# A change to a kernel

A Trainium2 kernel in raw Bass. Each change is traced through the code before it is run; then its result is given, and at the end why.

## The inputs

From the reference program:

~~~python
kernel_name = 'mk_early_fusion_d1_tok_img1024_r4_c33859'
~~~

The reference program's inputs, by name, type and shape:

~~~text
x: float32 [8, 64, 256, 4]
txt: float32 [8, 128, 256]
L0_tok_Wq_w: float32 [64, 64]
L0_tok_Wq_b: float32 [64]
L0_tok_Wk_w: float32 [64, 64]
L0_tok_Wk_b: float32 [64]
L0_tok_Wv_w: float32 [64, 64]
L0_tok_Wv_b: float32 [64]
L0_tok_w_bias: float32 [256, 256]
L0_tok_out_w: float32 [256, 256]
L0_tok_out_b: float32 [256]
L0_tok_ln_g: float32 [256]
L0_tok_ln_b: float32 [256]
L0_tok_local_mask: bool [256, 256]
L0_attn_W_in: float32 [256, 1024]
L0_attn_conv_w: float32 [512, 4]
L0_attn_conv_b: float32 [512]
L0_attn_W_x: float32 [512, 48]
L0_attn_W_dt: float32 [16, 512]
L0_attn_b_dt: float32 [512]
L0_attn_A_log: float32 [512, 16]
L0_attn_D: float32 [512]
L0_attn_W_out: float32 [512, 256]
L0_attn_gamma: float32 [256]
L0_attn_beta: float32 [256]
L0_ffn_norm_w: float32 [256]
L0_ffn_w_macro: float32 [4, 256]
L0_ffn_w_micro: float32 [4, 2, 256]
L0_ffn_w1: float32 [8, 512, 256]
L0_ffn_w2: float32 [8, 256, 512]
~~~

## The kernel

This version passes the check below. Parts that the changes do not touch are left out, as marked.

~~~python
from contextlib import ExitStack
import concourse.bass as bass
from concourse import mybir
F32 = mybir.dt.float32
BF16 = mybir.dt.bfloat16
F16 = mybir.dt.float16
I32 = mybir.dt.int32
ACT = mybir.ActivationFunctionType
ALU = mybir.AluOpType
AX = mybir.AxisListType.X
P = 128
B, F, L, H = 8, 64, 256, 4
LT = 128
D = H * F
T = L + LT
TB = T // P
LB = L // P
KB = D // P
DIN = 2 * D
M = DIN // P
S = 16
R = D // 16
TAPS = 4
G, EPG = 4, 2
E = G * EPG
FF = 512
FB = FF // P
LOOPS = 2
NX = LOOPS * E
LOG = G + E
W_TOP = 2.0 ** 14
LN_EPS, RMS_EPS, TOP_EPS = 1e-5, 1e-6, 1e-9
# ... lines 33 to 69 stand in the diff
        def sb(name, shape, dt=F32):
            return ctx.enter_context(nc.sbuf_tensor(name, shape, dt))
        def pb(name, shape):
            return ctx.enter_context(nc.psum_tensor(name, shape, F32))
        sems = {}
        def sem(name):
            sems[name] = ctx.enter_context(nc.semaphore(name))
            return sems[name]
        W1 = sb("W1", [P, 2, E, KB, FF], F16)
        W2 = sb("W2", [P, E, FB, D])
        WIN = sb("WIN", [P, KB, 2 * DIN])
        WX = sb("WX", [P, M, P])
        WDT = sb("WDT", [R, DIN])
        WOUT = sb("WOUT", [P, M, D])
        OW = sb("OW", [P, KB, D])
        WQ = sb("WQ", [F + 1, 4 * F])
        EWT = sb("EWT", [P, LB, L])
        ROW = sb("ROW", [P, len(ROWS), D])
        CHAN = sb("CHAN", [P, M, CH])
# ... lines 89 to 93 left out
        WSCALE = sb("WSCALE", [P, KB])
# ... lines 95 to 100 left out
        X = sb("X", [F + 1, H, L])
        YTT = sb("YTT", [P, KB, L])
        H1 = sb("H1", [P, TB, D])
        X2 = sb("X2", [P, TB, D])
        X2T = sb("X2T", [P, KB, T])
        STAT = sb("STAT", [P, TB, 6])
        MV = sb("MV", [P, TB, 2])
        VE = sb("VE", [P, TB])
        RSTD = sb("RSTD", [P, TB])
        U = sb("U", [P, M, T])
        SZ = sb("SZ", [P, M, T])
        DT = sb("DT", [R, T])
        BC3 = sb("BC3", [P, T], BF16)
        DEL = sb("DEL", [P, M, T])
        DU = sb("DU", [P, M, T])
        Y = sb("Y", [P, M, T])
        DA = sb("DA", [P, 2, M, T])
        DB = sb("DB", [P, M, T])
        HS = sb("HS", [P, M, T])
        HC = sb("HC", [P, 2, M, T])
        XB, EX, CONV = DB, HS, HS
        OPE, LNO = HC[:, 0], HC[:, 1]
        scratch = HC[:, :, :, :].rearrange("p a m t -> p (a m t)")
        EK = scratch[:, 0:1024].rearrange("p (b n) -> p b n", b=LB)
        SG = scratch[:, 1024:1536].rearrange("p (b n) -> p b n", b=LB)
        RES = scratch[:, 1536:2048].rearrange("p (b n) -> p b n", b=LB)
# ... lines 127 to 132 left out
        Z = sb("Z", [P, TB, D])
        ZN = sb("ZN", [P, TB, D])
        OUT = scratch[:, 0:TB * D].rearrange("p (b n) -> p b n", b=TB)
        ZNT = sb("ZNT", [P, LOOPS, 2, KB, T], F16)
        HH = sb("HH", [P, 2, FB, T])
        STAGE = HH[:, :, :, :].rearrange("p a f t -> p (a f t)").rearrange("p (s k n) -> p s k n", s=3, k=KB)
        SS = sb("SS", [P, TB])
        SSE = sb("SSE", [P, TB])
# ... lines 141 to 147 left out
        TOP = sb("TOP", [P, 6, TB, G])
        TS = sb("TS", [P, 2, TB])
        YS = sb("YS", [P, TB, D])
        COMB = sb("COMB", [P, LOOPS, TB, E])
        HP = pb("HP", [P, 2, 512])
        YP = pb("YP", [P, 2, 512])
# ... lines 154 to 162 stand in the diff
        prepared = ctx.enter_context(nc.semaphore("prepared"))
        prep_chain = ctx.enter_context(nc.semaphore("prep_chain"))
        arrived = ctx.enter_context(nc.semaphore("arrived"))
# ... lines 166 to 171 stand in the diff
        proj_done = sem("proj_done")
        q_exped = sem("q_exped")
        k_exped = sem("k_exped")
        kv_made = sem("kv_made")
        res_made = sem("res_made")
# ... lines 177 to 184 left out
        var4, rstd4 = sem("var4"), sem("rstd4")
        h1_scaled = sem("h1_scaled")
        h1_made = sem("h1_made")
        x2_made = sem("x2_made")
# ... lines 189 to 194 stand in the diff
        dbc_done = sem("dbc_done")
        dt_copied = sem("dt_copied")
        bc_split = sem("bc_split")
        delta_done = sem("delta_done")
        xb_made = sem("xb_made")
# ... lines 200 to 208 left out
        hc_made = sem("hc_made")
        y_summed = sem("y_summed")
# ... lines 211 to 217 stand in the diff
        zn_turned = [sem(f"zn_turned{j}") for j in range(LOOPS)]
        znt_high = [sem(f"znt_high{j}") for j in range(LOOPS)]
        znt_low = [sem(f"znt_low{j}") for j in range(LOOPS)]
        logits_done = [sem(f"logits_done{j}") for j in range(LOOPS)]
# ... lines 222 to 233 stand in the diff
        y_scaled = sem("y_scaled")
        y_added = sem("y_added")
        out_made = sem("out_made")
        stored = sem("stored")
        first, last = min(s.num for s in sems.values()), max(s.num for s in sems.values())
# ... lines 239 to 251 left out
        def _(sp):
            loads = [(WQ[:, :], w_qkv), (EWT[:, :, :], w_bias_t), (OW[:, :, :], out_w),
                     (ROW[:, :, :], rows), (IDENT[:, :], ident), (WIN[:, :, :], w_in),
                     (CHAN[:, :, :], chan), (WX[:, :, :], w_x), (WDT[:, :], w_dt), (WOUT[:, :, :], w_out),
# ... lines 256 to 282 stand in the diff
                            oi = out[i - 1].rearrange("(b p) d -> p b d", p=P)
                        else:
                            oi = out[bass.ds(i - 1, 1), :, :].rearrange("a (b p) d -> p (a b) d", p=P)
                        eng.dma_start(oi, OUT[:, :, :]).then_inc(stored, 16)
                        eng.wait_ge(stored, 16)
            def meet_sp(eng, i):
                turn = i + 1 if isinstance(i, int) else eng.snap(i + 1)
                eng.sem_inc(arrived, 1)
                eng.wait_ge(go, turn)
                eng.sem_inc(sp_seen, 1)
            run(sp, emit, meet_sp)
# ... lines 294 to 324 stand in the diff
                        pe.wait_ge(q_exped, LB)
                        for tb in range(LB):
                            for s in range(LB):
                                mm = mix_matmul(MP[:, tb, :], EWT[:, s, tb * P:(tb + 1) * P], EK[:, s, :], s, LB)
                            mm.then_inc(mixed, 1)
# ... lines 330 to 336 left out
                    elif stage == "mix_out":
# ... lines 338 to 342 left out
                        mm.then_inc(out_projected, 1)
                    elif stage == "turn_x2":
                        pe.wait_ge(x2_made, 1)
                        for kb in range(KB):
                            for tb in range(TB):
# ... lines 348 to 379 stand in the diff
                        mix_matmul(MP[:, k % 2, 0:T], PICK[:, k:k + 1].to_broadcast([P, P]), BC3[:, :], 0, 1)
                        if k >= 2:
                            pe.wait_ge(hc_made, k - 1)
                        mix_matmul(MP[:, 2 + k % 2, 0:T], PICK[:, S + k:S + k + 1].to_broadcast([P, P]), BC3[:, :], 0, 1)\
                            .then_inc(bc_cast, 1)
                    elif stage == "mamba_out":
                        pe.wait_ge(y_gated, 1)
                        for tb in range(TB):
                            for m in range(M):
                                mm = mix_matmul(MP[:, tb // 2, (tb % 2) * D:(tb % 2 + 1) * D],
                                                Y[:, m, tb * P:(tb + 1) * P], WOUT[:, m, :], m, M)
# ... lines 391 to 403 stand in the diff
                                for j, (a, b) in enumerate(((0, 0), (0, 1), (1, 0))):
                                    mm = mix_matmul(LGP[k][:, tb * LOG:(tb + 1) * LOG],
                                                    ZNT[:, k, a, kb, tb * P:(tb + 1) * P],
# ... lines 407 to 426 stand in the diff
            act.wait_ge(weights_in, 16 * 14)
            act.wait_ge(prep_chain, 1)
            nc.scalar.activation(EWT[:, :, :], EWT[:, :, :], ACT.Exp).then_inc(prepared, 1)
            nc.scalar.activation(CHAN[:, :, C_A:], CHAN[:, :, C_A:], ACT.Exp).then_inc(prep_chain, 1)
            act.wait_ge(prep_chain, 2)
# ... lines 432 to 446 stand in the diff
                                             ACT.Copy).then_inc(ytt_copied, 1)
# ... lines 448 to 461 stand in the diff
                    elif stage == "delta":
# ... lines 463 to 474 stand in the diff
                        if k == 0:
                            act.wait_ge(del_made, 1)
                        if k >= 2:
                            act.wait_ge(scanned, k - 1)
                        for m in range(M):
                            ins = nc.scalar.activation(DA[:, k % 2, m, 1:], DEL[:, m, 1:], ACT.Exp,
# ... lines 481 to 513 stand in the diff
                        act.wait_ge(w1_in[(E + k) % 3], 16 * ((E + k) // 3 + 1))
                        for kb in range(KB):
                            nc.scalar.activation(W1[:, 0, k, kb, :], STAGE[:, (E + k) % 3, kb, :], ACT.Copy,
                                                 scale=WSCALE[:, kb:kb + 1]).then_inc(w1_high, 1)
# ... lines 518 to 524 left out
        def _(dve):
# ... lines 526 to 537 left out
            def emit(dve, i, mamba, experts):
                count = [0]
                def link(ins):
                    count[0] += 1
                    ins.then_inc(v_chain, 1)
                    dve.wait_ge(v_chain, count[0])
# ... lines 544 to 557 left out
                def normalise(dst, src, blocks, rstd):
                    dve.wait_ge(rstd, 1)
                    for tb in range(blocks):
                        ins = v.tensor_scalar(dst[:, tb, :], src[:, tb, :], MV[:, tb, 0:1], RSTD[:, tb:tb + 1],
                                              ALU.subtract, ALU.mult)
                        if tb < blocks - 1:
# ... lines 564 to 572 stand in the diff
                def wide(ap):
# ... lines 574 to 589 stand in the diff
                        link(v.scalar_tensor_tensor(out=DD[:, :, :], in0=SG[:, :, :], scalar=1.0,
                                                    in1=MP[:, 0:LB, D:], op0=ALU.add, op1=ALU.mult))
                        link(v.reciprocal(DD[:, :, :], DD[:, :, :]))
                        v.tensor_tensor(YT[:, :, :], DD[:, :, :], MP[:, 0:LB, 0:D], ALU.mult).then_inc(yt_made, 1)
                    elif stage == "mix_out":
                        dve.wait_ge(out_projected, 1)
# ... lines 596 to 621 stand in the diff
                            a, b = 32 * q, 32 * q + 32
                            src = MP[a:b, 2, 0:T]
# ... lines 624 to 646 left out
                    elif stage == "scan":
# ... lines 648 to 657 left out
                        v.tensor_tensor_scan(wide(HS[:, :, :]), wide(DA[:, k % 2]), wide(DB[:, :, :]), 0.0,
                                             ALU.mult, ALU.add).then_inc(scanned, 1)
                        dve.wait_ge(scanned, k + 1)
                        if k >= 2:
                            dve.wait_ge(y_summed, k - 1)
                        v.tensor_tensor(HC[:, k % 2], HS[:, :, :],
# ... lines 664 to 670 stand in the diff
                                             MP[:, 0, :].rearrange("p (b n) -> p b n", b=2), ALU.add))
                        link(v.tensor_tensor(X2[:, 2, :], X2[:, 2, :], MP[:, 1, 0:D], ALU.add))
                        variance(X2, var3)
                        link(normalise(X2, X2, TB, rstd3))
                        link(v.tensor_tensor(X2[:, :, :], X2[:, :, :],
                                             ROW[:, 3:4, :].to_broadcast([P, TB, D]), ALU.mult))
                        link(v.tensor_tensor(X2[:, :, :], X2[:, :, :],
# ... lines 678 to 683 stand in the diff
                    elif stage == "w1_max":
                        dve.wait_ge(w1_in[k % 3], 16 * (k // 3 + 1))
                        v.tensor_reduce(WMAX[:, k, :], STAGE[:, k % 3], AX, ALU.max, apply_absolute_value=True).then_inc(w1_maxed, 1)
                    elif stage == "w1_scale":
# ... lines 688 to 700 left out
                        v.tensor_tensor(WRF[:, :, :], WRF[:, :, :], WSCALE[:, :].unsqueeze(2).to_broadcast([P, KB, LOG]),
                                        ALU.mult).then_inc(w1_scaled, 1)
                        dve.wait_ge(w1_scaled, 1)
# ... lines 704 to 711 stand in the diff
                                            ALU.mult).then_inc(zn_made[k], 1)
                        dve.wait_ge(znt_high[k], 1)
                        v.tensor_tensor(ZNT[:, k, 1], ZTP[k][:, :, 0:T], ZNT[:, k, 0], ALU.subtract)\
                            .then_inc(znt_low[k], 1)
                    elif stage == "weigh":
# ... lines 717 to 757 left out
                        link(v.tensor_tensor(weight, lead, kept, ALU.mult))
                        link(v.tensor_tensor(second, micro[:, :, :, 1], micro[:, :, :, 0], ALU.is_gt))
# ... lines 760 to 767 stand in the diff
                    elif stage == "handover":
                        if experts:
# ... lines 770 to 773 left out
        def _(pool):
            pool.wait_ge(prepared, 3)
            def emit(pool, i, mamba, experts):
# ... lines 777 to 780 left out
                for stage, k in schedule(mamba, experts):
# ... lines 782 to 790 left out
                    elif stage == "states_in":
                        pool.wait_ge(u_made, M)
                        for m in range(M):
# ... lines 794 to 800 stand in the diff
                        g.tensor_tensor(Y[:, :, :], Y[:, :, :], HC[:, k % 2], ALU.add).then_inc(y_summed, 1)
# ... lines 802 to 812 stand in the diff
                    elif stage == "w1_scale":
# ... lines 814 to 827 stand in the diff
                pool.sem_clear(range(first, last + 1))
                pool.sem_clear(arrived)
# ... lines 830 to 834 left out
def kernel(**inputs):
# ... lines 836 to 857 left out
        pick[32 * q + np.arange(32), np.arange(32)] = 1.0
    lower = np.tril(np.ones((G, G), np.float32), -1).reshape(1, 1, G * G)
# ... lines 860 to 866 stand in the diff
        "mask_t": mask_words.view(np.int32)[..., 0],
# ... lines 868 to 884 left out
    args = [nc.dram_tensor(f"in_{k}", v.shape, mybir.dt.from_np(v.dtype), kind="ExternalInput").ap()
            for k, v in arrays.items()]
    args.append(nc.dram_tensor("out_h", (B, T, D), F32, kind="ExternalOutput").ap())
# ... lines 888 to 890 left out
~~~

## The check

Each version is built for the chip and then run in the instruction-level simulator with its race detector on. The run must end, and the outputs must be finite and agree with the reference within bounds. A version can fail by a data race, a semaphore race, a deadlock, NaN or inf, wrong values, a read of memory that it has not written, or a refusal by the build. The simulator fills memory that was never written with NaN and refuses most reads of bytes that still belong to an earlier tile. The race detector takes semaphore waits and drains, with what follows from them, as order. Queue order serves between TensorE's matmuls and transposes, except in the row-tile case below; on another engine it does not order a compute instruction's write after an earlier compute instruction's read, whatever the distance. It also counts as data races, when nothing orders them, two engines on one PSUM bank and 32-partition quadrant, reads included; two matmuls from different row tiles of one tiling mode into one bank and quadrant; and two Pool instructions in which different Q7 cores both read or both write the same 16 partitions, the cores being counted from each operand's start partition. A wait on an engine's compute instruction covers its earlier compute instructions. Most reads of SBUF or PSUM bytes last written under another tensor's name are refused, padding included.

## Change 1, to the kernel above

~~~diff
--- before.py
+++ after.py
@@ -33,37 +33,54 @@
 ROWS = ("out_b", "ln_g", "ln_b", "gamma", "beta")
 C_CONV, C_CONVB, C_BDT, C_D, C_A = 0, TAPS, TAPS + 1, TAPS + 2, TAPS + 3
 CH = TAPS + 3 + S
+BESIDE = [
+    (0, "project", 0), (0, "project", 1), (2, "mix", 0), (5, "turn_mixed", 0), (6, "mix_out", 0),
+    (12, "turn_x2", 0), (13, "widen_x", 0), (13, "widen_x", 1), (13, "widen_x", 2), (13, "widen_x", 3),
+    (13, "u", 0), (13, "u", 1), (14, "u", 2), (15, "u", 3), (16, "states_in", 0), (17, "delta", 0),
+    (18, "widen_z", 0), (20, "ln", 0),
+] + [(20 + 2 * k, "scan", k) for k in range(S)] + [(57, "mamba_out", 0), (62, "route", 0), (62, "logits", 0)]
 def schedule(mamba, experts):
-    head = ["project", "mix", "turn_mixed", "mix_out", None, "turn_x2", "widen_x", "widen_z", "states_in", "delta"]
-    head = [[(name, 0)] if name else [] for name in head]
-    scans = [[("scan", k)] for k in range(S)]
-    tail = [[("mamba_out", 0)], [], [("route", 0), ("weigh", 0)]]
+    beside = [(at, name, k) for at, name, k in BESIDE if mamba]
+    steps = [("load", 0)] if mamba else []
     if not experts:
-        steps = [("load", 0)] + sum(head, [])
-        for k in range(S):
-            steps += scans[k] + [("w1_max", k) if k < E else ("w1_split", k - E)]
-            if k == E - 1:
-                steps.append(("w1_scale", 0))
-        return steps + sum(tail, []) + [("handover", 0)]
-    first, second = [("up", 0)], [("up", E), ("weigh", 1)]
-    for n in range(1, E):
-        first += [("up", n), ("down", n - 1)]
-        second += [("up", E + n), ("down", E + n - 1)]
-    first += [("down", E - 1), ("route", 1)]
-    second += [("down", 2 * E - 1)]
-    beside = head + [[]] + scans[0:3] + [[]] * (len(first) - len(head) - 4)
-    beside += scans[3:4] + [scans[4][:]] + [scans[5] + scans[6]] + scans[7:]
-    beside += [[]] + tail
-    if not mamba:
-        beside = []
-    steps = [("load", 0)] if mamba else []
-    both = first + second
-    for n in range(max(len(both), len(beside))):
-        steps += both[n:n + 1]
-        if n == len(both) - 1:
-            steps.append(("store", 0))
-        steps += beside[n] if n < len(beside) else []
-    return steps + ([("handover", 0)] if mamba else [])
+        order = [(name, k) for _, name, k in beside]
+        at = order.index(("mix", 0))
+        for e in range(E):
+            order.insert(at, ("w1_max", e))
+            at += 1 + e % 2
+        order.insert(order.index(("turn_x2", 0)), ("w1_scale", 0))
+        at = order.index(("turn_x2", 0)) + 1
+        for e in range(E):
+            order.insert(at, ("w1_split", e))
+            at += 2
+        steps += order
+    else:
+        units = []
+        for n in range(1, NX + 1):
+            ups = [("up", n, 0), ("up", n, 1)] if n < NX else []
+            downs = [("down", n - 1, 0), ("down", n - 1, 1)]
+            if n == E:
+                units += downs + [("route", 1)] + ups[:1] + [("logits", 1)] + ups[1:] + [("weigh", 1)]
+            else:
+                for j in range(2):
+                    units += ups[j:j + 1] + downs[j:j + 1]
+        units.append(("store", 0))
+        done = 0
+        for unit in units:
+            while beside and beside[0][0] <= done:
+                steps.append(beside.pop(0)[1:])
+            steps.append(unit)
+            done += unit[0] in ("up", "down")
+        steps += [one[1:] for one in beside]
+    steps = [one if len(one) == 2 else (one[0], one[1:]) for one in steps]
+    if mamba:
+        steps += [("up", (NX, 0)), ("up", (NX, 1)), ("weigh", 0), ("handover", 0)]
+    placed = []
+    for name, k in steps:
+        placed.append((name, k))
+        if name == "scan" and k:
+            placed.append(("sum_y", k - 1))
+    return placed
 def fusion_kernel(nc, x, txt, w_qkv, w_bias_t, mask_t, out_w, rows, w_in, chan, w_x, w_dt, w_out,
                   w_route, norm_w, w1, w2, ident, pick, lower, out):
     with ExitStack() as ctx:
@@ -154,9 +171,11 @@
         MP = pb("MP", [P, 4, 512])
         def y_out(tb):
             return YP[:, tb // 2, (tb % 2) * D:(tb % 2 + 1) * D]
+        BANKS = (3, 0, 1, 3)
         ZTP = (MP[:, 2:4], HP)
         LGP = (MP[:, 1, D:D + TB * LOG], YP[:, 1, D:D + TB * LOG])
         weights_in = ctx.enter_context(nc.semaphore("weights_in"))
+        first_x_in = ctx.enter_context(nc.semaphore("first_x_in"))
         w2_in = ctx.enter_context(nc.semaphore("w2_in"))
         mask_in = ctx.enter_context(nc.semaphore("mask_in"))
         v_prep = ctx.enter_context(nc.semaphore("v_prep"))
@@ -166,6 +185,7 @@
         go = ctx.enter_context(nc.semaphore("go"))
         sp_seen = ctx.enter_context(nc.semaphore("sp_seen"))
         x_in = sem("x_in")
+        txt_in = sem("txt_in")
         v_chain = sem("v_chain")
         s_chain = sem("s_chain")
         g_chain = sem("g_chain")
@@ -189,6 +209,7 @@
         x2_turned = sem("x2_turned")
         x2t_copied = sem("x2t_copied")
         widened = sem("widened")
+        z_widened = sem("z_widened")
         conv_done = sem("conv_done")
         u_made = sem("u_made")
         sz_made = sem("sz_made")
@@ -211,7 +232,6 @@
         y_gated = sem("y_gated")
         mamba_projected = sem("mamba_projected")
         h2_copied = sem("h2_copied")
-        squares = [sem(f"squares{j}") for j in range(LOOPS)]
         ms_made = [sem(f"ms_made{j}") for j in range(LOOPS)]
         rms_made = [sem(f"rms_made{j}") for j in range(LOOPS)]
         zn_made = [sem(f"zn_made{j}") for j in range(LOOPS)]
@@ -222,12 +242,13 @@
         lg_shifted = [sem(f"lg_shifted{j}") for j in range(LOOPS)]
         lg_exped = [sem(f"lg_exped{j}") for j in range(LOOPS)]
         weighed = [sem(f"weighed{j}") for j in range(LOOPS)]
+        squares = sem("squares")
         z_made = sem("z_made")
         w1_in = [sem(f"w1_in{j}") for j in range(3)]
         w1_maxed = sem("w1_maxed")
         top_in, top_out = sem("top_in"), sem("top_out")
         w1_scaled = sem("w1_scaled")
-        w1_high, w1_timed, w1_low = sem("w1_high"), sem("w1_timed"), sem("w1_low")
+        w1_high, w1_low = sem("w1_high"), sem("w1_low")
         hidden = sem("hidden")
         silued = sem("silued")
         y_done = sem("y_done")
@@ -256,27 +277,31 @@
                      (WRF[:, :, :], w_route), (NW[:, :], norm_w), (PICKF[:, :], pick), (LOWER[:, :, :], lower),
                      ]
             sp.dma_start(MASK, mask_t).then_inc(mask_in, 16)
+            sp.dma_start(X[0:F, :, :], x[0]).then_inc(first_x_in, 16)
             for dst, src in loads:
                 sp.dma_start(dst, src).then_inc(weights_in, 16)
             def emit(eng, i, mamba, experts):
                 for stage, _k in schedule(mamba, experts):
                     if stage == "load":
-                        if isinstance(i, int):
-                            xi, ti = x[i], txt[i]
-                        else:
-                            xi = x[bass.ds(i, 1), :, :, :].rearrange("a c h l -> (a c) h l")
-                            ti = txt[bass.ds(i, 1), :, :].rearrange("a t d -> (a t) d")
+                        ti = txt[i] if isinstance(i, int) else txt[bass.ds(i, 1), :, :].rearrange("a t d -> (a t) d")
+                        eng.dma_start(H1[:, LB, :], ti).then_inc(txt_in, 16)
+                    if stage == "turn_mixed":
+                        eng.wait_ge(proj_done, LB)
+                        xi = x[i + 1] if isinstance(i, int) else \
+                            x[bass.ds(i + 1, 1), :, :, :].rearrange("a c h l -> (a c) h l")
                         eng.dma_start(X[0:F, :, :], xi).then_inc(x_in, 16)
-                        eng.dma_start(H1[:, LB, :], ti).then_inc(x_in, 16)
                     if stage in ("w1_max", "w1_split"):
                         n = _k + (E if stage == "w1_split" else 0)
                         if 3 <= n < E + 3:
                             eng.wait_ge(w1_maxed, n - 2)
                         if n >= E + 3:
-                            eng.wait_ge(w1_low, n - E - 2)
+                            eng.wait_ge(w1_low, KB * (n - E - 2))
                         eng.dma_start(STAGE[:, n % 3], w1[:, _k]).then_inc(w1_in[n % 3], 16)
-                        if n == E - 1:
-                            eng.dma_start(W2[:, :, :, :], w2).then_inc(w2_in, 16)
+                    if stage == "mamba_out" and not experts:
+                        eng.dma_start(W2[:, :, :, :], w2).then_inc(w2_in, 16)
+                        eng.wait_ge(w2_in, 16)
+                    if stage == "handover":
+                        eng.wait_ge(x_in, 16)
                     if stage == "store":
                         eng.wait_ge(out_made, 1)
                         if isinstance(i, int):
@@ -294,31 +319,30 @@
         @block.tensor
         def _(pe):
             pe.wait_ge(prepared, 3)
+            pe.wait_ge(first_x_in, 16)
             def emit(pe, i, mamba, experts):
+                ahead = 1 if experts else NX
                 def mix_matmul(out_, lhsT, rhs, k, n):
                     return nc.tensor.matmul(out_, lhsT, rhs, start=(k == 0), stop=(k == n - 1))
-                def second_layer(n):
-                    e = n % E
-                    pe.wait_ge(silued, FB * (n + 1))
-                    for tb in range(TB):
-                        if tb % 2 == 0 and n % E:
-                            pe.wait_ge(y_scaled, TB * (n - 1 - n // E) + min(tb + 2, TB))
-                        if tb == 0 and n == E:
-                            pe.wait_ge(y_added, TB * n)
-                        if tb == 2 and n == E:
+                def second_layer(n, half):
+                    if n:
+                        pe.wait_ge(silued, FB * (n + 1 - ahead))
+                    if n % E:
+                        pe.wait_ge(y_scaled, TB * (n - 1 - n // E) + min(2 * half + 2, TB))
+                    if n == E:
+                        pe.wait_ge(y_added, TB * n)
+                        if half:
                             pe.wait_ge(lg_shifted[1], 2)
+                    for tb in range(2 * half, min(2 * half + 2, TB)):
                         for fb in range(FB):
-                            mm = mix_matmul(y_out(tb), HH[:, n % 2, fb, tb * P:(tb + 1) * P], W2[:, e, fb, :], fb, FB)
-                        if tb % 2 or tb == TB - 1:
-                            mm.then_inc(y_done, 1)
+                            mm = mix_matmul(y_out(tb), HH[:, n % 2, fb, tb * P:(tb + 1) * P], W2[:, n % E, fb, :], fb, FB)
+                    mm.then_inc(y_done, 1)
                 for stage, k in schedule(mamba, experts):
                     if stage == "project":
-                        pe.wait_ge(x_in, 32)
-                        for lb in range(LB):
-                            for h in range(H):
-                                mm = mix_matmul(MP[:, 2 * lb + h // 2, (h % 2) * D:(h % 2 + 1) * D],
-                                                X[:, h, lb * P:(lb + 1) * P], WQ[:, :], 0, 1)
-                            mm.then_inc(proj_done, 1)
+                        for h in range(H):
+                            mm = mix_matmul(MP[:, 2 * k + h // 2, (h % 2) * D:(h % 2 + 1) * D],
+                                            X[:, h, k * P:(k + 1) * P], WQ[:, :], 0, 1)
+                        mm.then_inc(proj_done, 1)
                     elif stage == "mix":
                         pe.wait_ge(kv_made, LB)
                         pe.wait_ge(res_made, LB)
@@ -348,32 +372,36 @@
                                 mm = nc.tensor.transpose(MP[:, kb, tb * P:(tb + 1) * P],
                                                          X2[:, tb, kb * P:(kb + 1) * P], IDENT[:, :])
                         mm.then_inc(x2_turned, 1)
-                    elif stage in ("widen_x", "widen_z"):
+                    elif stage == "widen_x":
                         pe.wait_ge(x2t_copied, 1)
-                        for m in range(M) if stage == "widen_x" else range(M, 2 * M):
-                            if m >= M:
-                                pe.wait_ge(conv_done, m - M + 1)
-                            for kb in range(KB):
-                                mm = mix_matmul(MP[:, (m + 2) % 4, 0:T], WIN[:, kb, m * P:(m + 1) * P],
-                                                X2T[:, kb, :], kb, KB)
-                            mm.then_inc(widened, 1)
+                        for kb in range(KB):
+                            mm = mix_matmul(MP[:, (k + 2) % 4, 0:T], WIN[:, kb, k * P:(k + 1) * P], X2T[:, kb, :], kb, KB)
+                        mm.then_inc(widened, 1)
                     elif stage == "states_in":
                         pe.wait_ge(u_made, M)
-                        pe.wait_ge(sz_made, 1)
                         for m in range(M):
                             mm = mix_matmul(MP[:, 2, 0:T], WX[:, m, :], U[:, m, :], m, M)
                         mm.then_inc(dbc_done, 1)
                     elif stage == "delta":
                         pe.wait_ge(dt_copied, 1)
-                        pe.wait_ge(sz_made, M)
                         for m in range(M):
                             if m == M - 1:
-                                pe.wait_ge(bc_split, 1)
-                            mix_matmul(MP[:, (m + 3) % 4, 0:T], WDT[:, m * P:(m + 1) * P], DT[:, :], 0, 1)\
+                                pe.wait_ge(xb_made, 1)
+                            mix_matmul(MP[:, BANKS[m], 0:T], WDT[:, m * P:(m + 1) * P], DT[:, :], 0, 1)\
                                 .then_inc(delta_done, 1)
+                    elif stage == "widen_z":
+                        for m in range(M):
+                            if m < M - 1:
+                                pe.wait_ge(xb_made, M if m == 0 else m + 1)
+                            else:
+                                pe.wait_ge(sz_made, 1)
+                            for kb in range(KB):
+                                mm = mix_matmul(MP[:, BANKS[m], 0:T], WIN[:, kb, (M + m) * P:(M + m + 1) * P],
+                                                X2T[:, kb, :], kb, KB)
+                            mm.then_inc(z_widened, 1)
                     elif stage == "scan":
                         if k == 0:
-                            pe.wait_ge(xb_made, M)
+                            pe.wait_ge(sz_made, M)
                             pe.wait_ge(bc_split, 1)
                         if k >= 2:
                             pe.wait_ge(db_made, k - 1)
@@ -391,13 +419,14 @@
                         mm.then_inc(mamba_projected, 1)
                     elif stage == "route":
                         if k:
-                            pe.wait_ge(silued, FB * E)
+                            pe.wait_ge(silued, FB * (E - ahead))
                         for tb in range(TB):
                             pe.wait_ge(zn_made[k], tb + 1)
                             for kb in range(KB):
                                 mm = nc.tensor.transpose(ZTP[k][:, kb, tb * P:(tb + 1) * P],
                                                          ZN[:, tb, kb * P:(kb + 1) * P], IDENT[:, :])
                         mm.then_inc(zn_turned[k], 1)
+                    elif stage == "logits":
                         pe.wait_ge(znt_low[k], 1)
                         for tb in range(TB):
                             for kb in range(KB):
@@ -407,20 +436,20 @@
                                                     WR[:, b, kb, :], 3 * kb + j, 3 * KB)
                         mm.then_inc(logits_done[k], 1)
                     elif stage == "up":
-                        loop = k // E
-                        if k == 0:
-                            pe.wait_ge(w2_in, 16)
-                        for fb in range(FB):
-                            n = FB * k + fb
-                            if n % (FB * E) >= 2:
-                                pe.wait_ge(silued, n - 1)
+                        n, half = k
+                        if half == 0 and n % E == 0:
+                            pe.wait_ge(znt_low[n // E % LOOPS], 1)
+                        for fb in (2 * half, 2 * half + 1):
+                            before = FB * (n - ahead) + fb - 2
+                            if before >= 0 and (n % E or half):
+                                pe.wait_ge(silued, before + 1)
                             for kb in range(KB):
                                 for j, (a, b) in enumerate(((0, 0), (0, 1), (1, 0))):
-                                    mm = mix_matmul(HP[:, fb % 2, 0:T], W1[:, a, k % E, kb, fb * P:(fb + 1) * P],
-                                                    ZNT[:, loop, b, kb, :], 3 * kb + j, 3 * KB)
+                                    mm = mix_matmul(HP[:, fb % 2, 0:T], W1[:, a, n % E, kb, fb * P:(fb + 1) * P],
+                                                    ZNT[:, n // E % LOOPS, b, kb, :], 3 * kb + j, 3 * KB)
                             mm.then_inc(hidden, 1)
                     elif stage == "down":
-                        second_layer(k)
+                        second_layer(*k)
             run(pe, emit, meet)
         @block.scalar
         def _(act):
@@ -432,15 +461,15 @@
             nc.scalar.mul(CHAN[:, :, C_A:], CHAN[:, :, C_A:], -1.0).then_inc(prepared, 1)
             act.wait_ge(prepared, 3)
             def emit(act, i, mamba, experts):
+                ahead = 1 if experts else NX
                 for stage, k in schedule(mamba, experts):
                     if stage == "project":
-                        for lb in range(LB):
-                            act.wait_ge(proj_done, lb + 1)
-                            pj = MP[:, 2 * lb:2 * lb + 2, :].rearrange("p b (h n) -> p (b h) n", n=D)
-                            nc.scalar.activation(EK[:, lb, D:].rearrange("p (h n) -> p h n", h=H), pj[:, :, F:2 * F],
-                                                 ACT.Exp).then_inc(k_exped, 1)
-                            nc.scalar.activation(SG[:, lb, :].rearrange("p (h n) -> p h n", h=H), pj[:, :, 0:F],
-                                                 ACT.Exp, scale=-1.0).then_inc(q_exped, 1)
+                        act.wait_ge(proj_done, k + 1)
+                        pj = MP[:, 2 * k:2 * k + 2, :].rearrange("p b (h n) -> p (b h) n", n=D)
+                        nc.scalar.activation(EK[:, k, D:].rearrange("p (h n) -> p h n", h=H), pj[:, :, F:2 * F],
+                                             ACT.Exp).then_inc(k_exped, 1)
+                        nc.scalar.activation(SG[:, k, :].rearrange("p (h n) -> p h n", h=H), pj[:, :, 0:F],
+                                             ACT.Exp, scale=-1.0).then_inc(q_exped, 1)
                     elif stage == "turn_mixed":
                         act.wait_ge(yt_turned, 1)
                         nc.scalar.activation(YTT[:, :, :].rearrange("p k t -> p (k t)"), MP[:, 2, :],
@@ -448,14 +477,13 @@
                     elif stage == "turn_x2":
                         act.wait_ge(x2_turned, 1)
                         nc.scalar.activation(X2T[:, :, :], MP[:, 0:KB, 0:T], ACT.Copy).then_inc(x2t_copied, 1)
-                    elif stage == "widen_x":
-                        for m in range(M):
-                            act.wait_ge(conv_done, m + 1)
-                            nc.scalar.activation(U[:, m, :], CONV[:, m, :], ACT.Silu).then_inc(u_made, 1)
+                    elif stage == "u":
+                        act.wait_ge(conv_done, k + 1)
+                        nc.scalar.activation(U[:, k, :], CONV[:, k, :], ACT.Silu).then_inc(u_made, 1)
                     elif stage == "widen_z":
                         for m in range(M):
-                            act.wait_ge(widened, M + m + 1)
-                            nc.scalar.activation(SZ[:, m, :], MP[:, (m + 2) % 4, 0:T], ACT.Silu).then_inc(sz_made, 1)
+                            act.wait_ge(z_widened, m + 1)
+                            nc.scalar.activation(SZ[:, m, :], MP[:, BANKS[m], 0:T], ACT.Silu).then_inc(sz_made, 1)
                     elif stage == "states_in":
                         act.wait_ge(dbc_done, 1)
                         nc.scalar.activation(DT[:, :], MP[0:R, 2, 0:T], ACT.Copy).then_inc(dt_copied, 1)
@@ -463,12 +491,13 @@
                         act.wait_ge(u_made, M)
                         for m in range(M):
                             act.wait_ge(delta_done, m + 1)
-                            nc.scalar.activation(XB[:, m, :], MP[:, (m + 3) % 4, 0:T], ACT.Identity,
+                            nc.scalar.activation(XB[:, m, :], MP[:, BANKS[m], 0:T], ACT.Identity,
                                                  bias=CHAN[:, m, C_BDT:C_BDT + 1]).then_inc(xb_made, 1)
                         act.wait_ge(xb_made, M)
                         nc.scalar.activation(EX[:, :, :], XB[:, :, :], ACT.Abs).then_inc(s_chain, 1)
                         act.wait_ge(s_chain, 1)
                         nc.scalar.activation(EX[:, :, :], EX[:, :, :], ACT.Exp, scale=-1.0).then_inc(ex_made, 1)
+                    elif stage == "ln":
                         act.wait_ge(ope_made, 1)
                         nc.scalar.activation(LNO, OPE, ACT.Ln).then_inc(ln_made, 1)
                     elif stage == "scan":
@@ -481,33 +510,35 @@
                                                        scale=CHAN[:, m, C_A + k:C_A + k + 1])
                         ins.then_inc(da_made, 1)
                     elif stage == "route":
-                        if not k:
-                            act.wait_ge(z_made, 1)
-                        for tb in range(TB):
-                            if k:
-                                act.wait_ge(y_added, TB * (E - 1) + tb + 1)
-                            nc.scalar.activation(ZN[:, tb, :], (Z if k else X2)[:, tb, :], ACT.Square,
-                                                 accum_out=SS[:, tb:tb + 1]).then_inc(squares[k], 1)
+                        for tb in range(TB if k else 0):
+                            act.wait_ge(y_added, TB * (E - 1) + tb + 1)
+                            nc.scalar.activation(ZN[:, tb, :], Z[:, tb, :], ACT.Square,
+                                                 accum_out=SS[:, tb:tb + 1]).then_inc(squares, 1)
                         act.wait_ge(zn_turned[k], 1)
                         nc.scalar.activation(ZNT[:, k, 0], ZTP[k][:, :, 0:T], ACT.Copy).then_inc(znt_high[k], 1)
                     elif stage == "weigh":
                         act.wait_ge(lg_shifted[k], 2)
                         nc.scalar.activation(PR[:, :, :], LG[:, :, :], ACT.Exp).then_inc(lg_exped[k], 1)
-                    elif stage == "down" and k % E < E - 1:
-                        for tb in range(TB):
-                            act.wait_ge(y_done, 2 * k + tb // 2 + 1)
-                            if k:
-                                act.wait_ge(y_added, TB * (k - 1) + tb + 1)
-                            if k == E and tb == 0:
+                    elif stage == "down" and k[0] % E < E - 1:
+                        n, half = k
+                        for tb in range(2 * half, min(2 * half + 2, TB)):
+                            act.wait_ge(y_done, 2 * n + half + 1)
+                            if n:
+                                act.wait_ge(y_added, TB * (n - 1) + tb + 1)
+                            if n == E and tb == 0:
                                 act.wait_ge(weighed[1], 1)
                             nc.scalar.activation(YS[:, tb, :], y_out(tb), ACT.Copy,
-                                                 scale=COMB[:, k // E, tb, k % E:k % E + 1]).then_inc(y_scaled, 1)
+                                                 scale=COMB[:, n // E, tb, n % E:n % E + 1]).then_inc(y_scaled, 1)
                     elif stage == "up":
-                        if k >= 2:
-                            act.wait_ge(y_done, 2 * (k - 1))
-                        for fb in range(FB):
-                            act.wait_ge(hidden, FB * k + fb + 1)
-                            nc.scalar.activation(HH[:, k % 2, fb, :], HP[:, fb % 2, 0:T], ACT.Silu,
+                        n, half = k
+                        if half == 0:
+                            if experts and n >= 2:
+                                act.wait_ge(y_done, 2 * (n - 1))
+                            if not experts:
+                                act.wait_ge(w1_low, KB * E)
+                        for fb in (2 * half, 2 * half + 1):
+                            act.wait_ge(hidden, FB * (n - ahead) + fb + 1)
+                            nc.scalar.activation(HH[:, n % 2, fb, :], HP[:, fb % 2, 0:T], ACT.Silu,
                                                  scale=UNSCALE[:, 0:1]).then_inc(silued, 1)
                     elif stage == "w1_split":
                         act.wait_ge(w1_scaled, 1)
@@ -564,9 +595,9 @@
                             ins.then_inc(v_chain, 1)
                             count[0] += 1
                     return ins
-                def add_expert(n):
-                    for tb in range(TB):
-                        dve.wait_ge(y_done, 2 * n + tb // 2 + 1)
+                def add_expert(n, half):
+                    for tb in range(2 * half, min(2 * half + 2, TB)):
+                        dve.wait_ge(y_done, 2 * n + half + 1)
                         dve.wait_ge(y_added, TB * n)
                         v.scalar_tensor_tensor(out=Z[:, tb, :], in0=y_out(tb), scalar=COMB[:, n // E, tb, n % E:n % E + 1],
                                                in1=Z[:, tb, :], op0=ALU.mult, op1=ALU.add).then_inc(y_added, 1)
@@ -574,16 +605,15 @@
                     return ap.rearrange("p m t -> p (m t)")
                 for stage, k in schedule(mamba, experts):
                     if stage == "project":
-                        for lb in range(LB):
-                            pj = MP[:, 2 * lb:2 * lb + 2, :].rearrange("p b (h n) -> p (b h) n", n=D)
-                            dve.wait_ge(k_exped, lb + 1)
-                            dve.wait_ge(q_exped, lb + 1)
-                            v.tensor_tensor(EK[:, lb, 0:D].rearrange("p (h n) -> p h n", h=H),
-                                            EK[:, lb, D:].rearrange("p (h n) -> p h n", h=H),
-                                            pj[:, :, 2 * F:3 * F], ALU.mult).then_inc(kv_made, 1)
-                            v.tensor_tensor(RES[:, lb, :].rearrange("p (h n) -> p h n", h=H),
-                                            ROW[:, 0, :].rearrange("p (h n) -> p h n", h=H),
-                                            pj[:, :, 3 * F:4 * F], ALU.add).then_inc(res_made, 1)
+                        pj = MP[:, 2 * k:2 * k + 2, :].rearrange("p b (h n) -> p (b h) n", n=D)
+                        dve.wait_ge(k_exped, k + 1)
+                        dve.wait_ge(q_exped, k + 1)
+                        v.tensor_tensor(EK[:, k, 0:D].rearrange("p (h n) -> p h n", h=H),
+                                        EK[:, k, D:].rearrange("p (h n) -> p h n", h=H),
+                                        pj[:, :, 2 * F:3 * F], ALU.mult).then_inc(kv_made, 1)
+                        v.tensor_tensor(RES[:, k, :].rearrange("p (h n) -> p h n", h=H),
+                                        ROW[:, 0, :].rearrange("p (h n) -> p h n", h=H),
+                                        pj[:, :, 3 * F:4 * F], ALU.add).then_inc(res_made, 1)
                     elif stage == "mix":
                         dve.wait_ge(q_exped, LB)
                         dve.wait_ge(mixed, LB)
@@ -596,26 +626,25 @@
                         dve.wait_ge(res_made, LB)
                         link(v.tensor_tensor(H1[:, 0:LB, :], RES[:, :, :],
                                              MP[:, 3, :].rearrange("p (b n) -> p b n", b=LB), ALU.add))
-                        dve.wait_ge(x_in, 32)
+                        dve.wait_ge(txt_in, 16)
                         variance(H1, var1)
                         normalise(X2, H1, LB, rstd1).then_inc(h1_scaled, 1)
                         dve.wait_ge(h1_made, 1)
                         variance(H1, var2)
                         normalise(X2, H1, TB, rstd2).then_inc(x2_made, 1)
                     elif stage == "widen_x":
-                        for m in range(M):
-                            dve.wait_ge(widened, m + 1)
-                            xin = MP[:, (m + 2) % 4, 0:T]
-                            link(v.tensor_scalar(CONV[:, m, :], xin, CHAN[:, m, TAPS - 1:TAPS],
-                                                 CHAN[:, m, C_CONVB:C_CONVB + 1], ALU.mult, ALU.add))
-                            for j in range(1, TAPS):
-                                ins = v.scalar_tensor_tensor(out=CONV[:, m, j:], in0=xin[:, 0:T - j],
-                                                             scalar=CHAN[:, m, TAPS - 1 - j:TAPS - j],
-                                                             in1=CONV[:, m, j:], op0=ALU.mult, op1=ALU.add)
-                                if j < TAPS - 1:
-                                    link(ins)
-                                else:
-                                    ins.then_inc(conv_done, 1)
+                        dve.wait_ge(widened, k + 1)
+                        xin = MP[:, (k + 2) % 4, 0:T]
+                        link(v.tensor_scalar(CONV[:, k, :], xin, CHAN[:, k, TAPS - 1:TAPS],
+                                             CHAN[:, k, C_CONVB:C_CONVB + 1], ALU.mult, ALU.add))
+                        for j in range(1, TAPS):
+                            ins = v.scalar_tensor_tensor(out=CONV[:, k, j:], in0=xin[:, 0:T - j],
+                                                         scalar=CHAN[:, k, TAPS - 1 - j:TAPS - j],
+                                                         in1=CONV[:, k, j:], op0=ALU.mult, op1=ALU.add)
+                            if j < TAPS - 1:
+                                link(ins)
+                            else:
+                                ins.then_inc(conv_done, 1)
                     elif stage == "states_in":
                         dve.wait_ge(dt_copied, 1)
                         for q in (1, 2, 3):
@@ -664,7 +693,9 @@
                                         MP[:, 2 + k % 2, 0:T].unsqueeze(1).to_broadcast([P, M, T]), ALU.mult)\
                             .then_inc(hc_made, 1)
                     elif stage == "mamba_out":
-                        dve.wait_ge(y_summed, S)
+                        dve.wait_ge(y_summed, S - 1)
+                        dve.wait_ge(hc_made, S)
+                        link(v.tensor_tensor(Y[:, :, :], Y[:, :, :], HC[:, (S - 1) % 2], ALU.add))
                         v.tensor_tensor(Y[:, :, :], Y[:, :, :], SZ[:, :, :], ALU.mult).then_inc(y_gated, 1)
                         dve.wait_ge(mamba_projected, 1)
                         link(v.tensor_tensor(X2[:, 0:2, :], X2[:, 0:2, :],
@@ -678,6 +709,10 @@
                                              ROW[:, 4:5, :].to_broadcast([P, TB, D]), ALU.add))
                         link(v.tensor_tensor(H1[:, :, :], H1[:, :, :], X2[:, :, :], ALU.add))
                         variance(H1, var4)
+                        dve.wait_ge(rstd4, 1)
+                        link(v.tensor_tensor(SSE[:, :], MV[:, :, 1], RSTD[:, :], ALU.mult))
+                        link(v.tensor_tensor(SSE[:, :], SSE[:, :], RSTD[:, :], ALU.mult))
+                        v.tensor_scalar(SSE[:, :], SSE[:, :], RMS_EPS, None, ALU.add).then_inc(ms_made[0], 1)
                         normalise(X2, H1, TB, rstd4).then_inc(z_made, 1)
                         dve.wait_ge(z_made, 1)
                         dve.wait_ge(v_chain, count[0])
@@ -704,8 +739,10 @@
                         link(v.tensor_copy(WR[:, 0], WRF[:, :, :]))
                         link(v.tensor_tensor(WR[:, 1], WRF[:, :, :], WR[:, 0], ALU.subtract))
                     elif stage == "route":
-                        dve.wait_ge(squares[k], TB)
-                        v.tensor_scalar(SSE[:, :], SS[:, :], 1.0 / D, RMS_EPS, ALU.mult, ALU.add).then_inc(ms_made[k], 1)
+                        if k:
+                            dve.wait_ge(squares, TB)
+                            v.tensor_scalar(SSE[:, :], SS[:, :], 1.0 / D, RMS_EPS, ALU.mult, ALU.add)\
+                                .then_inc(ms_made[1], 1)
                         dve.wait_ge(rms_made[k], 1)
                         for tb in range(TB):
                             v.tensor_scalar(ZN[:, tb, :], (Z if k else X2)[:, tb, :], RMS[:, tb:tb + 1], None,
@@ -760,8 +797,15 @@
                         comb = COMB[:, k].rearrange("p b (g e) -> p b g e", e=EPG)
                         link(v.tensor_tensor(comb[:, :, :, 1], second, weight, ALU.mult))
                         v.tensor_tensor(comb[:, :, :, 0], weight, comb[:, :, :, 1], ALU.subtract).then_inc(weighed[k], 1)
-                    elif stage == "down" and k % E == E - 1:
-                        add_expert(k)
+                    elif stage == "w1_split":
+                        dve.wait_ge(w1_high, KB * (k + 1))
+                        slot = STAGE[:, (E + k) % 3]
+                        for kb in range(KB):
+                            v.scalar_tensor_tensor(out=W1[:, 1, k, kb, :], in0=slot[:, kb, :], scalar=WSCALE[:, kb:kb + 1],
+                                                   in1=W1[:, 0, k, kb, :], op0=ALU.mult, op1=ALU.subtract)\
+                                .then_inc(w1_low, 1)
+                    elif stage == "down" and k[0] % E == E - 1:
+                        add_expert(*k)
                     elif stage == "store":
                         dve.wait_ge(y_added, TB * NX)
                         v.tensor_tensor(OUT[:, :, :], H2[:, :, :], Z[:, :, :], ALU.add).then_inc(out_made, 1)
@@ -794,7 +838,7 @@
                             g.tensor_scalar(Y[:, m, :], U[:, m, :], CHAN[:, m, C_D:C_D + 1], None, ALU.mult)\
                                 .then_inc(y_started, 1)
                         pool.wait_ge(y_started, M)
-                    elif stage == "scan":
+                    elif stage == "sum_y":
                         pool.wait_ge(hc_made, k + 1)
                         if k:
                             pool.wait_ge(y_summed, k)
@@ -802,11 +846,12 @@
                     elif stage == "mamba_out":
                         power(RSTD[:, :], VE[:, :], var3, rstd3, 1)
                         power(RSTD[:, :], VE[:, :], var4, rstd4, 1)
-                    elif stage == "down" and k % E < E - 1:
-                        for tb in range(TB):
-                            pool.wait_ge(y_scaled, TB * (k - k // E) + tb + 1)
-                            if k:
-                                pool.wait_ge(y_added, TB * (k - 1) + tb + 1)
+                    elif stage == "down" and k[0] % E < E - 1:
+                        n, half = k
+                        for tb in range(2 * half, min(2 * half + 2, TB)):
+                            pool.wait_ge(y_scaled, TB * (n - n // E) + tb + 1)
+                            if n:
+                                pool.wait_ge(y_added, TB * (n - 1) + tb + 1)
                             g.tensor_tensor(Z[:, tb, :], Z[:, tb, :], YS[:, tb, :], ALU.add).then_inc(y_added, 1)
                     elif stage == "route":
                         power(RMS[:, :], SSE[:, :], ms_made[k], rms_made[k], 1)
@@ -814,14 +859,6 @@
                         pool.wait_ge(top_in, 1)
                         g.partition_all_reduce(TOPW[:, 1:2], TOPW[:, 0:1], P, bass.bass_isa.ReduceOp.max)\
                             .then_inc(top_out, 1)
-                    elif stage == "w1_split":
-                        pool.wait_ge(w1_high, KB * (k + 1))
-                        slot = STAGE[:, (E + k) % 3]
-                        for kb in range(KB):
-                            g.tensor_scalar(slot[:, kb, :], slot[:, kb, :], WSCALE[:, kb:kb + 1], None,
-                                            ALU.mult).then_inc(w1_timed, 1)
-                        pool.wait_ge(w1_timed, KB * (k + 1))
-                        g.tensor_tensor(W1[:, 1, k], slot, W1[:, 0, k], ALU.subtract).then_inc(w1_low, 1)
             def meet_pool(pool, i):
                 pool.wait_ge(arrived, 4)
                 pool.drain()
@@ -860,7 +897,7 @@
     mask_words = np.zeros((P, LB, L, 4), np.uint8)
     mask_words[..., 0] = _blocks(t["tok_local_mask"].T)
     arrays = {
-        "x": a["x"].transpose(0, 1, 3, 2),
+        "x": np.concatenate([a["x"], a["x"][:1]]).transpose(0, 1, 3, 2),
         "txt": a["txt"],
         "w_qkv": w_qkv,
         "w_bias_t": _blocks(t["tok_w_bias"].T),
~~~

### Trace

1. Hunks in order.
- BESIDE and `schedule`: `up` and `down` become halves keyed `(n, half)`. The first `up` of a batch moves to the end of the previous emit as n=16. New stages are `u`, `ln`, `logits`, `sum_y`.
- Semaphores: `first_x_in`, `txt_in`, `z_widened` added; one `squares`; `w1_timed` dropped. `BANKS=(3,0,1,3)` added.
- SP: X prefetch at `turn_mixed`, W2 load at `mamba_out`, `x_in` wait at `handover`.
- PE: per-k `project` and `widen_x`, `widen_z` after `delta`, half-split layers, `ahead`.
- ACT: the same splits; squares only for k=1.
- DVE: SSE from MV/RSTD, last Y sum, the low half of W1.
- Pool: `sum_y`, half adds, `w1_split` removed.
- Host: x has 9 batches.

2. Schedule, prologue. `mix` is at index 2. The `w1_max` insertions land at 2,3,5,6,8,9,11,12, followed by `w1_scale`, then `turn_x2`. The splits alternate: s0, widen_x 0, s1, ..., s7, u 3. `w1_scale` precedes all splits. On SP, n=3 waits `w1_maxed` 1, n=10 waits 8, and n=11 waits `w1_low` KB*1=2, which is the split of n=8, the previous owner of slot 2. Each producer stands earlier on its engine; this closes.

3. Schedule, steady. n=1..7 give 28 halves, and the downs of 7 give 30; then come route 1, up (8,0), logits 1, up (8,1), weigh 1. The total is 62 halves, so `mamba_out` (57) and `route`/`logits` 0 (62) precede `store`. Then come up (16,0), (16,1), `weigh` 0, `handover`. Every entry converts to `(name, k)` and `(name, (n, half))`, and handlers unpack `k` only for up and down.

4. X. The first copy goes on `first_x_in`, and `pe.wait_ge(first_x_in, 16)` precedes its read. The next copy waits `proj_done` LB=2, after the last X read. SP waits `x_in` 16 at `handover` before it increments `arrived`, so the barrier orders the next `project`. With mamba i at most 7 the index is 8, and the concatenated x has 9 entries. `txt_in` is awaited by DVE before the variance over H1. Closed.

5. W2. It is loaded in the prologue, and SP itself waits `w2_in` 16 before arriving. The first `down` follows the `go` meeting. PE's removed wait is replaced.

6. Up counts with ahead=1. up(1,0): before is -2 and -1, no wait; HP's last use was before the meeting. up(1,1): fb=2 gives before=0, wait silued 1. up(8,0) skips the wait, but route 1 waited `FB * (E - ahead)`=28, all of ups 1..7, and `znt_low[1]` closes the ACT and DVE reads of ZTP[1]=HP. up(8,1) waits 29. up(16,0) skips; down 15 has waited silued 60 earlier on PE. In the prologue ahead=16, so hidden runs 1..4 and silued 1..4. Both counts restart after the clear, and n=1 uses `hidden` 1. Closed.

7. HH. ACT up n waits y_done 2(n-1): n=2 needs 2 (down 0), n=8 needs 14, n=16 needs 30 (down 14, same parity 0). The prologue's up writes HH[0], the alias of STAGE; ACT waits `w1_low` KB*E=16, which is all of DVE's reads, and those follow the DMA and `w1_high`. down(0) reads HH[0] after the meeting. Closed.

8. W1 for the prologue's up. Does PE wait for the low half? `znt_low[0]` comes from a DVE instruction later than all splits, and DVE waited `w1_high` for each of them. A wait on an engine's compute instruction covers its earlier compute instructions, so, with those `w1_high` waits, both halves are ordered. The new `scalar_tensor_tensor` computes slot*WSCALE minus high, from SBUF operands all starting at partition 0. Closed.

9. YP. down(1,0) waits y_scaled 2, bank 0; down(1,1) waits 3, bank 1. down(9,0) waits 3*7+2=23: 21 from downs 0..6 plus two of down 8. down 8 waits y_added 24, and its bank 1 half waits `lg_shifted[1]`. Logits 1 writes YP bank 1 after squares that waited y_added 22..24, so add_expert(7,1) has read it. The y_added increments of DVE and Pool do not mix: Pool's down 8 follows y_scaled, y_done 17, hence y_added 24. Closed.

10. Mamba banks. widen_x k uses 2,3,0,1, free after `x2t_copied`, which follows H1's reads of bank 3. states_in writes bank 2 after u_made 4. Delta writes 3,0,1, then bank 3 after xb_made 1. widen_z m=0 (bank 3) waits xb_made 4, m=1 (bank 0) waits 2, m=2 (bank 1) waits 3, and the last (bank 3) waits sz_made 1. Scan 0 waits sz_made 4 and bc_split, freeing banks 0..3. The Trainium skill page on PSUM asks for guarding by bank and quadrant; these waits do it. ACT's DT read of bank 2 precedes DVE's read through `dt_copied`.

11. Does moving `ln` after `widen_z` deadlock? The lines where DVE makes OPE and waits are left out. At worst DVE stops in delta until `ln_made`. Between them ACT and PE run widen_z and units 18..20 (n=5, down 4), whose adds are Pool's. Nothing there needs DVE beyond earlier stages. Closed.

12. sum_y. Scan k on DVE waits y_summed k-1 for k>=2, that is sum_y 0..k-2; sum_y k-2 stands after scan k-1, hence before scan k in Pool's order. There are 15 sums. DVE waits y_summed 15 and hc_made 16, then adds HC[1] through `link` before gating. Y has one writer at a time.

13. SSE. X2 is (H1-mean)*rstd, so its mean square is var*rstd^2, equal to the removed squares over D. DVE waits rstd4 first, and both products are linked. Pool's earlier SSE read ended at rms_made[1], which DVE awaited in route 1. ZN no longer gets ACT squares for k=0, and DVE's overwrite comes after `znt_high[1]`. ACT's route 0 reads only ZTP[0], so its z_made wait is not missed.

14. ZTP[0] covers MP banks 2 and 3, last read by DVE before zn_made. LGP[0] in bank 1 is written after znt_low[0], later than DVE's mamba_out reads. ZNT loop 0 is overwritten after zn_turned[0], a PE instruction behind ups 1..7; matmuls complete in order by the skill's TensorE page. weigh 0 writes COMB[:,0] after store's y_added 48, so all its readers are done. The closure holds.

15. OUT occupies the first 768 words of HC[:,0]; sum_y 14, its last Pool reader, was awaited in mamba_out. The three new semaphores replace removed ones nearly one for one, and `first_x_in` lies outside the cleared set with one 16 increment. The body of `meet` is left out.

16. No fault was found. The riskiest new access is the prologue's up reading W1 and overwriting STAGE through HH; `act.wait_ge(w1_low, KB * E)` and PE's `znt_low` wait close it. The forecast is a pass.

Verdict before the run: it passes the check (chance of passing: 86 in 100).

### Result

The version passed the check.

## Why change 1 passed

A near version failed with a data race:

~~~text
RaceCondition: Single-core race (core 0)
READ(HC) without proper synchronization with prior op WRITE(HC) which is DVE instruction #144, but this READ is only synchronized with DVE instructions through #143.
Prior Instruction I-3152 : DVE TensorTensor wait:S[y_summed]>=14 out=[dt.float32@HC_set+1536:[[3072, 128], [1, 1536]]] in=[dt.float32@HS_set:[[1536, 128], [1, 1536]], dt.float32@MP_set+1536:[[2048, 128], [0, 4], [1, 384]]] op=AluOpType.mult  update:S[hc_made]++1
[cut]
~~~

From that version to this one:

~~~diff
--- before.py
+++ after.py
@@ -695,4 +695,5 @@
                     elif stage == "mamba_out":
                         dve.wait_ge(y_summed, S - 1)
+                        dve.wait_ge(hc_made, S)
                         link(v.tensor_tensor(Y[:, :, :], Y[:, :, :], HC[:, (S - 1) % 2], ALU.add))
                         v.tensor_tensor(Y[:, :, :], Y[:, :, :], SZ[:, :, :], ALU.mult).then_inc(y_gated, 1)
~~~

The sixteenth term of Y could most easily have broken. The parent waited `y_summed, S`, and Pool made every addition behind `hc_made, k + 1`. Now `sum_y` runs only for 0 to 14, and DVE itself adds `HC[:, (S - 1) % 2]`, that is `HC[:, 1]`, just after its own product wrote it.

`dve.wait_ge(y_summed, S - 1)` reaches 15 through `sum_y` 14, which waited only `hc_made` 15. It says nothing of the sixteenth product. `dve.wait_ge(hc_made, S)` waits for that product's own increment.

The near version lacks only this wait. Its message names a write at `HC_set+1536`, which is `HC[:, 1]`, from an instruction waiting `y_summed` 14 and incrementing `hc_made`: scan 15's product. DVE was synchronized through #143, likely the scan behind `dve.wait_ge(scanned, k + 1)`, but not #144. The cut message does not name the reader; it is likely the new addition.

The deciding rule is the check's: the race detector takes semaphore waits and drains as order, so a read on DVE needs synchronization with DVE's own earlier write. The Trainium skill's VectorE page also says that DRAIN does not make a same-engine read-after-write safe. Whether this pair reads stale data on a chip was not run.

The trace in hindsight. The forecast was right. Step 12 decided it: "DVE waits y_summed 15 and hc_made 16", though it did not say that the second wait orders DVE against itself, and step 16 ranked `W1`/`STAGE` as riskier.

In step 11, `widen_z` enters when 18 halves are done, so only two follow it before `ln`, up (5, 1) and down (4, 1). Its conclusion stands.

Step 11 rested on the left-out lines that make `OPE`. Step 4's range of i and the clearing behind steps 6 and 15 rested partly on the left-out body of `run` and `meet`. The pass settles the `ln` deadlock doubt in the simulator.

To carry over. When the last step of a sum moves from Pool onto the engine that produced its term, check that a wait on the increment of that last product or of a later compute instruction of that engine, or an explicit drain, stands before the consumer, because a count returned by the other engine covers only the terms it had waited for.
